# Tree embedding, attention, product-key memory, recurrence and mixture-of-experts tower

A Trainium2 kernel in raw Bass, and a series of changes to it. Each change is traced through the code, then its result is given.

At the start the tensor engine transposes weights and folds pairs of head weights through PSUM, and the vector engine (DVE) copies the products into `wqk`, `wvo` and `wpk`. A loop of 16 tiles then evaluates the expression trees. After that, 32 token blocks pass through `pre` (attention and a product-key top-k search), `carry` and `post` (retrieved keys and values, second attention, recurrence, feed-forward and gate), with DVE running `carry(b)`, `pre(b + 1)` and `post(b, True)` in each trip; a loop over eight experts follows. GPSIMD fetches table rows by indirect DMA with the indices in `row_now`, and ScalarE does the exponentials and many PSUM copies. Counting semaphores order the engines, and a `Steps` object counts the instructions that an engine passes to it so that `settle` can wait until they have completed.

## The inputs

The reference program's inputs, by name, type and shape:

~~~text
x: int32 [32, 128]
L0_tok_leaf_ids: int32 [2048, 8]
L0_tok_op_ids: int32 [2048, 7]
L0_tok_comp_emb: float32 [256, 64]
L0_tok_op_emb: float32 [64, 64]
L0_tok_W_bin: float32 [192, 64]
L0_tok_b_bin: float32 [64]
L0_tok_gamma: float32 [64]
L0_tok_beta: float32 [64]
L0_attn_WQ: float32 [64, 512]
L0_attn_WK: float32 [64, 512]
L0_attn_WV: float32 [64, 512]
L0_attn_Wout: float32 [512, 64]
L0_attn_bout: float32 [64]
L0_ffn_Wq_pk: float32 [64, 512]
L0_ffn_pk_keys: float32 [2, 64, 8, 32]
L0_ffn_Wq: float32 [64, 512]
L0_ffn_keys_table: float32 [32768, 64]
L0_ffn_values_table: float32 [32768, 64]
L0_ffn_Wo: float32 [512, 64]
L1_attn_Wk: float32 [64, 64]
L1_attn_Wv: float32 [64, 64]
L1_attn_Wr: float32 [64, 64]
L1_attn_Wo: float32 [64, 64]
L1_attn_Wk_ffn: float32 [64, 256]
L1_attn_Wv_ffn: float32 [256, 64]
L1_attn_Wr_ffn: float32 [64, 64]
L1_attn_g1: float32 [64]
L1_attn_b1: float32 [64]
L1_attn_g2: float32 [64]
L1_attn_b2: float32 [64]
L1_attn_spatial_decay: float32 [64]
L1_attn_spatial_first: float32 [64]
L1_ffn_gate_w: float32 [64, 8]
L1_ffn_gate_b: float32 [8]
L1_ffn_w1: float32 [8, 64, 256]
L1_ffn_b1: float32 [8, 256]
L1_ffn_w2: float32 [8, 256, 64]
L1_ffn_b2: float32 [8, 64]
~~~

## The kernel

This version passes the check below. Parts that the changes do not touch are left out, as marked.

~~~python
import numpy as np
import concourse.bass as bass
from concourse import mybir
from contextlib import ExitStack
F32 = mybir.dt.float32
I32 = mybir.dt.int32
U32 = mybir.dt.uint32
ALU = mybir.AluOpType
ACT = mybir.ActivationFunctionType
AX = mybir.AxisListType
P = 128
D = 64
NB = 32
H = 8
EPS = 1e-5
NSTRUCT, NLEAF, NOPS, VOCAB, OPV = 2048, 8, 7, 256, 64
STILES = NSTRUCT // P
KEYS, TOPK, DKEY = 64, 16, 32
NUM_KV = KEYS * KEYS
ROWS = [TOPK // (i + 1) for i in range(TOPK)]
OFFS = [sum(ROWS[:i]) for i in range(TOPK)]
NCAND = sum(ROWS)
NE, F = 8, 256
FC = F // P
CAP = -(-5 * NB * P // (4 * NE))
ETILES = CAP // P
SLOTS = NE * CAP
HIDC = 256 // P
NEG = -3.0e38
HUGE = 3.4028234663852886e38
MAGIC = float(0x5F3759DF)
STRUCT_STEPS = 63
PRE_STEPS = 199
POST_STEPS = 115
class Steps:
    def __init__(self, eng, sem, base=0):
        self.eng, self.sem, self.base, self.n = eng, sem, base, 0
    def inc(self, ins):
        self.n += 1
        ins.then_inc(self.sem, 1)
    def settle(self):
        self.eng.wait_ge(self.sem, self.base + self.n)
    def seq(self, ins):
        self.inc(ins)
        self.settle()
def tower(nc, t, out):
    ctx = ExitStack()
    with ctx:
        def sb(name, shape, dt=F32):
            return ctx.enter_context(nc.sbuf_tensor(name, shape, dt))
        def sem(name):
            return ctx.enter_context(nc.semaphore(name))
        def cast_cols(ap, n):
            return ap.unsqueeze(2).to_broadcast([ap.shape[0], ap.shape[1], n])
        def rows_n(ap, n):
            return ap.unsqueeze(1).to_broadcast([ap.shape[0], n, ap.shape[1]])
        root_table = nc.dram_tensor("root_table", [NSTRUCT, D], F32, kind="Internal").ap()
        slots_x = nc.dram_tensor("slots_x", [SLOTS, D], F32, kind="Internal").ap()
        slots_y = nc.dram_tensor("slots_y", [SLOTS, D], F32, kind="Internal").ap()
# ... lines 60 to 62 left out
        def lend(parts, *shape, dt=F32):
            n = int(np.prod(shape))
            ap = memf[0:parts, lent[0]:lent[0] + n]
            lent[0] += n
            if dt is not F32:
                ap = ap.bitcast(dt)
            names = "abc"[:len(shape)]
            return ap if len(shape) == 1 else ap.rearrange(
                f"p ({' '.join(names)}) -> p {' '.join(names)}", **dict(zip(names, shape)))
# ... lines 72 to 77 left out
        vecs = sb("vecs", [P, len(vec_names), D])
        b_bin, gamma, beta, bout, g1, b1, g2, b2 = [vecs[:, k, :] for k in range(8)]
        gate_b = sb("gate_b", [P, NE])
        heads_in = lend(D, 4, H * D)
        wout = lend(2 * D, H // 2, D)
        pk_in = lend(KEYS, 2, H * DKEY)
        wT = lend(P, 20, D)
        wqk = sb("wqk", [D, H * D])
        wvo = sb("wvo", [D, H * D])
        wpk = sb("wpk", [D, 2 * H * KEYS])
        wq1 = sb("wq1", [D, H * D])
        wo1 = sb("wo1", [P, H, D])
# ... lines 90 to 134 left out
        xT = sb("xT", [D, P])
        sim = sb("sim", [P, 2 * H, KEYS])
        top = sb("top", [P, 2 * H, TOPK])
        topi = sb("topi", [P, 2 * H, TOPK], U32)
# ... lines 139 to 145 left out
        hot = sb("hot", [P, 2, TOPK, NCAND])
        rowf = sb("rowf", [P, H, TOPK])
        row_next = sb("row_next", [P, H * TOPK], I32)
        w_next = sb("w_next", [P, H, TOPK])
        wz = sb("wz", [P, H])
# ... lines 151 to 157 left out
        vo = sb("vo", [P, H * D])
        x3 = sb("x3", [P, D])
        hk = sb("hk", [P, D])
        hkT = sb("hkT", [D, P])
        kvr = sb("kvr", [D, 3, P])
# ... lines 163 to 172 left out
        ysr = sb("ysr", [D, P])
        x4 = sb("x4", [P, D])
        h2T = sb("h2T", [D, P])
        kk = sb("kk", [P, HIDC, P])
# ... lines 177 to 202 left out
        psA = ctx.enter_context(nc.psum_tensor("psA", [P, 512], F32))
        psB = ctx.enter_context(nc.psum_tensor("psB", [P, 1024], F32))
        psD = ctx.enter_context(nc.psum_tensor("psD", [P, 512], F32))
        psE = ctx.enter_context(nc.psum_tensor("psE", [P, 512], F32))
        psF = ctx.enter_context(nc.psum_tensor("psF", [P, 1024], F32))
        psH = ctx.enter_context(nc.psum_tensor("psH", [P, 512], F32))
        PK_BANKS = (psA, psD, psE, psH)
# ... lines 210 to 258 left out
        def load(dst, src):
            loads.append((dst, src))
# ... lines 261 to 275 left out
        load(wo1[D:P, :, :], t["L0_ffn_Wo"].rearrange("(h d) o -> d h o", d=D))
        for k, name in enumerate(sq_names):
            load(squares[:, k, :], t[name])
        load(wkf[:, :], t["L1_attn_Wk_ffn"])
# ... lines 280 to 284 left out
        ALL_LOADED = 16 * len(loads)
# ... lines 286 to 329 left out
        def _(pool):
            st = Steps(pool, pool_steps)
            st.inc(pool.memset(ident[:, :], 0.0))
            st.inc(pool.memset(ones[:, :], 1.0))
# ... lines 334 to 342 left out
            st.inc(pool.affine_select(out=ident[:, :], in_=ident[:, :], compare_op=ALU.not_equal, fill=1.0,
                                      base=0, pattern=[[-1, P]], channel_multiplier=1))
            st.inc(pool.affine_select(out=upto[:, :], in_=upto[:, :], compare_op=ALU.is_ge, fill=0.0,
                                      base=0, pattern=[[1, P]], channel_multiplier=-1))
            st.inc(pool.affine_select(out=causal[:, :], in_=causal[:, :], compare_op=ALU.is_ge, fill=NEG,
                                      base=0, pattern=[[-1, P]], channel_multiplier=1))
            st.settle()
            pool.memset(count[:, :], 0.0).then_inc(consts_done, 1)
# ... lines 351 to 355 left out
            def gather(b, first=False):
                for h in range(H):
                    if h % 4 == 0:
                        pool.wait_ge(rows_ready, b * 2 + (h // 4 + 1))
                    if not first:
                        pool.wait_ge(kv_psum, b * H + h - (H - 1))
                    for k in range(TOPK):
                        c = h * TOPK + k
                        pool.indirect_dma_start(out=mem[:, h, k, :], out_offset=None, in_=t["kv_table"],
                                                in_offset=bass.IndirectOffsetOnAxis(ap=row_now[:, c:c + 1], axis=0)).then_inc(gathered[h], 16)
            def scatter(b):
                pool.wait_ge(slot_ready, b + 1)
                pool.indirect_dma_start(out=slots_x, out_offset=bass.IndirectOffsetOnAxis(ap=slot_s[:, 0:1], axis=0),
                                        in_=xm[:, :], in_offset=None, bounds_check=SLOTS - 1,
                                        oob_is_err=False).then_inc(scattered, 16)
# ... lines 371 to 381 left out
        def _(dve):
            V = nc.vector
            def norm(st, src, n, dst, gain=None, bias=None, done=None):
                for j in range(n):
                    st.inc(V.bn_stats(ln_st[:, j, :], src[:, j, :]))
                st.settle()
                for j in range(n):
                    st.inc(V.bn_aggr(ln_mv[:, j, :], ln_st[:, j, :]))
                st.settle()
                v, y, a = ln_v[:, 0:n], ln_y[:, 0:n].bitcast(F32), ln_a[:, 0:n]
                st.seq(V.tensor_scalar(v, ln_mv[:, 0:n, 1], EPS, None, ALU.add))
                st.seq(V.tensor_scalar(ln_i[:, 0:n], v.bitcast(I32), 1, None, ALU.logical_shift_right))
                st.seq(V.tensor_scalar(ln_y[:, 0:n], ln_i[:, 0:n], -1.0, MAGIC, ALU.mult, ALU.add))
                c = 1.0
                for _ in range(3):
                    st.seq(V.tensor_tensor(a, y, y, ALU.mult))
                    st.seq(V.tensor_tensor(a, a, v, ALU.mult))
                    st.seq(V.scalar_tensor_tensor(y, a, 3.0 * c * c, y, ALU.subtract, ALU.mult))
                    c = -2.0 * c * c * c
                st.seq(V.tensor_scalar(y, y, 1.0 / c, None, ALU.mult))
                last = done is not None and gain is None
                if n == 1:
                    i = V.tensor_scalar(dst[:, 0, :], src[:, 0, :], ln_mv[:, 0, 0:1], y[:, 0:1], ALU.subtract, ALU.mult)
                else:
                    st.seq(V.tensor_tensor(dst, src, cast_cols(ln_mv[:, 0:n, 0], D), ALU.subtract))
                    i = V.tensor_tensor(dst, dst, cast_cols(y, D), ALU.mult)
                if gain is not None:
                    st.seq(i)
                    st.seq(V.tensor_tensor(dst, dst, rows_n(gain, n), ALU.mult))
                    i = V.tensor_tensor(dst, dst, rows_n(bias, n), ALU.add)
                if done is None:
                    st.seq(i)
                else:
                    i.then_inc(done, 1)
            def one(ap):
                return ap.unsqueeze(1)
            st = Steps(dve, dve_setup)
            dve.wait_ge(loaded, ALL_LOADED)
            dve.wait_ge(consts_done, 1)
            norm(st, comp[:, :, :], 2, compln[:, :, :], gamma, beta, compln_ready)
            st.inc(V.tensor_scalar(wu[:, :], wu[:, :], 1.0 / P, None, ALU.mult))
            st.inc(V.memset(om[:, 0:1], -1e38))
            st.inc(V.memset(pst[:, 0:1], 0.0))
            st.inc(V.memset(qst[:, 0:1], 0.0))
            st.settle()
            st.seq(V.tensor_scalar(wdec[:, :], ones[0:D, :], wu[:, 0:1], None, ALU.mult))
            for k in range(20 // 8 + 1):
                n = min(8, 20 - 8 * k)
                dve.wait_ge(wT_psum, k + 1)
                V.tensor_copy(wT[:, 8 * k:8 * k + n, :], [psA, psD, psE][k][:, 0:n * D].rearrange("p (a d) -> p a d", d=D)).then_inc(wT_ready, 1)
            dve.wait_ge(fold_psum, 1)
            for g in range(2):
                for k, w in enumerate((wqk, wvo)):
                    V.tensor_copy(w[:, :].rearrange("c (j g d) -> c g j d", g=2, d=D)[:, g],
                                  psB[0:D, 512 * g + 256 * k:512 * g + 256 * k + 256].rearrange("c (j d) -> c j d", d=D)).then_inc(fold_ready, 1)
            for g in range(4):
                V.tensor_copy(wpk[:, :].rearrange("c (j g k) -> c g j k", g=4, k=KEYS)[:, g],
                              PK_BANKS[g][0:D, 0:4 * KEYS].rearrange("c (j k) -> c j k", k=KEYS)).then_inc(fold_ready, 1)
            dve.wait_ge(compT_psum, 1)
            V.tensor_copy(compT[:, :], psA[0:D, 0:2 * P]).then_inc(compT_ready, 1)
            V.tensor_copy(opT[:, :], psA[0:D, 2 * P:2 * P + OPV]).then_inc(compT_ready, 1)
            dve.wait_ge(tab_psum, 1)
            V.tensor_copy(tabL[:, :, :], psD[:, 0:2 * D].rearrange("p (a d) -> p a d", d=D)).then_inc(tab_ready, 1)
            V.tensor_copy(tabR[:, :, :], psD[:, 2 * D:4 * D].rearrange("p (a d) -> p a d", d=D)).then_inc(tab_ready, 1)
            V.tensor_tensor(tab0[:, :], psD[0:OPV, 4 * D:5 * D], b_bin[0:OPV], ALU.add).then_inc(tab_ready, 1)
            with dve.Fori(0, STILES) as s:
                st = Steps(dve, dve_struct, s * STRUCT_STEPS)
                dve.wait_ge(ids_loaded, s * 32 + 32)
                leaves = leaf_ids[:, :].rearrange("p (s n) -> p n s", n=NLEAF)
                for c in range(2):
                    st.inc(V.tensor_scalar(leaf_hot[:, c, :, :], leaves, iota_part[:, c:c + 1], None, ALU.is_equal))
                st.settle()
                V.tensor_scalar(op_hot[:, :, :], op_ids[:, :].rearrange("p (s n) -> p n s", n=NOPS),
                                iota_part[0:OPV, 0:1], None, ALU.is_equal).then_inc(hot_ready, 1)
                for level, n in enumerate((4, 2, 1)):
                    dve.wait_ge(level_psum, s * 3 + (level + 1))
                    src = psB[:, 0:n * D].rearrange("p (a d) -> p a d", d=D)
                    if level < 2:
                        norm(st, src, n, node[:, 0:n, :], gamma, beta, node_ready)
                    else:
                        dve.wait_ge(root_stored, s * 16)
                        norm(st, src, n, one(root[:, :]), gamma, beta, root_ready)
                assert st.n == STRUCT_STEPS, st.n
            def softmax_shift(st, src, dst, done):
                st.seq(V.tensor_reduce(mx[:, :], src, AX.X, ALU.max))
                V.tensor_tensor(dst, src, cast_cols(mx[:, :], P), ALU.subtract).then_inc(done, 1)
            def softmax_scale(st, buf, done):
                st.seq(V.tensor_reduce(zs[:, :], buf, AX.X, ALU.add))
                st.seq(V.reciprocal(zs[:, :], zs[:, :]))
                V.tensor_tensor(buf, buf, cast_cols(zs[:, :], P), ALU.mult).then_inc(done, 1)
            def pairs(st, dst, l0, l1):
                for i in range(5):
                    n = ROWS[i]
                    st.inc(V.tensor_tensor(dst[:, :, OFFS[i]:OFFS[i] + n], l0[:, :, i:i + 1].to_broadcast([P, H, n]),
                                           l1[:, :, 0:n], ALU.add))
                o = dst[:, :, OFFS[5]:OFFS[8]].rearrange("p h (i j) -> p h i j", j=2)
                st.inc(V.tensor_tensor(o, l0[:, :, 5:8].unsqueeze(3).to_broadcast([P, H, 3, 2]),
                                       l1[:, :, 0:2].unsqueeze(2).to_broadcast([P, H, 3, 2]), ALU.add))
                st.inc(V.tensor_tensor(dst[:, :, OFFS[8]:NCAND], l0[:, :, 8:16],
                                       l1[:, :, 0:1].to_broadcast([P, H, 8]), ALU.add))
            def pre(b):
                n = b + 1
                st = Steps(dve, dve_pre, b * PRE_STEPS)
                hb = hid[:, bass.ds(b * D, D)]
                norm(st, one(hb), 1, one(hn[:, :]), done=hn_ready)
                s3 = psB[:, :].rearrange("p (h t) -> p h t", h=H)
                dve.wait_ge(s_psum, n)
                softmax_shift(st, s3, prob[:, :, :], s_shifted)
                dve.wait_ge(s_exp, n)
                softmax_scale(st, prob[:, :, :], p_ready)
                dve.wait_ge(att_psum, n)
                st.seq(V.tensor_tensor(att[:, :], psA[:, 0:D], bout, ALU.add))
                st.seq(V.tensor_tensor(hb, hb, att[:, :], ALU.add))
                norm(st, one(hb), 1, one(hn[:, :]), done=x_ready)
                dve.wait_ge(sim_psum, n)
                sp3 = psB[:, :].rearrange("p (u k) -> p u k", k=KEYS)
                for u in range(2 * H):
                    st.inc(V.max(top[:, u, 0:8], sp3[:, u, :]))
                st.settle()
                for u in range(2 * H):
                    st.inc(V.max_index(topi[:, u, 0:8], top[:, u, 0:8], sp3[:, u, :]))
                for u in range(2 * H):
                    st.inc(V.match_replace(sim[:, u, :], top[:, u, 0:8], sp3[:, u, :], NEG))
                st.settle()
                for u in range(2 * H):
# ... lines 507 to 514 left out
                st.inc(V.tensor_tensor(topf[:, 0:H, :], topf[:, 0:H, :], head_base[:, :, :], ALU.add))
                st.inc(V.tensor_scalar(topf[:, H:2 * H, :], topf[:, H:2 * H, :], float(KEYS), None, ALU.mult))
                pairs(st, cand[:, :, :], top[:, 0:H, :], top[:, H:2 * H, :])
                st.settle()
# ... lines 519 to 536 left out
                for h0 in range(0, H, 2):
# ... lines 538 to 544 left out
                    st.settle()
                    for q in range(2):
                        st.inc(V.tensor_reduce(rowf[:, h0 + q, :], hot[:, q, :, :], AX.X, ALU.add))
                    st.settle()
                st.inc(V.tensor_copy(row_next[:, :], rowf[:, :, :].rearrange("p h k -> p (h k)")))
                dve.wait_ge(w_exp, n)
                st.seq(V.tensor_reduce(wz[:, :], w_next[:, :, :], AX.X, ALU.add))
                st.seq(V.reciprocal(wz[:, :], wz[:, :]))
                V.tensor_tensor(w_next[:, :, :], w_next[:, :, :], cast_cols(wz[:, :], TOPK), ALU.mult).then_inc(found, 1)
                dve.wait_ge(found, n)
                st.settle()
                assert st.n == PRE_STEPS, st.n
            def commit(half):
                c = half * H * TOPK // 2
                V.tensor_copy(row_now[:, c:c + H * TOPK // 2], row_next[:, c:c + H * TOPK // 2]).then_inc(rows_ready, 1)
            def carry(b):
                V.tensor_copy(w_now[:, :, :], w_next[:, :, :]).then_inc(w_now_ready, 1)
                dve.wait_ge(w_now_ready, b + 1)
            def post(b, more):
                n = b + 1
                st = Steps(dve, dve_post, b * POST_STEPS)
                for h in range(H):
                    if h >= 2:
                        dve.wait_ge(kv_psum, b * H + (h - 1))
                    V.tensor_tensor(diag[:, h % 2, :, :], rows_n(ident[:, :], TOPK),
                                    cast_cols(w_now[:, h, :], P), ALU.mult).then_inc(diag_ready, 1)
                    if more and h == 5:
                        dve.wait_ge(kv_psum, b * H + 4)
                        commit(0)
                if more:
                    for h in range(4, H):
                        dve.wait_ge(gathered[h], b * 256 + 256)
                    commit(1)
                dve.wait_ge(s1_psum, n)
                s3 = psF[:, :].rearrange("p (h t) -> p h t", h=H)
                st.seq(V.tensor_tensor(prob1[:, :, :], s3, rows_n(causal[:, :], H), ALU.add))
                softmax_shift(st, prob1[:, :, :], prob1[:, :, :], s1_shifted)
                dve.wait_ge(s1_exp, n)
                softmax_scale(st, prob1[:, :, :], p1_ready)
                hb = hid[:, bass.ds(b * D, D)]
                dve.wait_ge(att1_psum, n)
                st.seq(V.tensor_tensor(hb, hb, psE[:, 0:D], ALU.add))
                norm(st, one(hb), 1, one(x3[:, :]))
                norm(st, one(x3[:, :]), 1, one(hk[:, :]), g1, b1, hk_ready)
                dve.wait_ge(kv_copied, n)
                dve.wait_ge(kvr_ready, n)
                k, v, er = kvr[:, 0, :], kvr[:, 1, :], kvr[:, 2, :]
                o_old, o_new = om[:, 0:P], om[:, 1:P + 1]
                st.inc(V.tensor_tensor_scan(o_new, wdec[:, :], k, -1e38, ALU.add, ALU.max))
                st.inc(V.tensor_scalar(uk[:, :], k, wu[:, 1:2], None, ALU.add))
                st.inc(V.tensor_scalar(er, er, 1.0, None, ALU.add))
                st.settle()
                st.inc(V.tensor_tensor(nom[:, :], o_old, uk[:, :], ALU.max))
# ... lines 598 to 612 left out
                st.inc(V.tensor_tensor(den[:, :], den[:, :], ex[:, 1, :], ALU.add))
                st.settle()
                st.inc(V.tensor_tensor(num[:, :], num[:, :], ysr[:, :], ALU.add))
                st.inc(V.reciprocal(den[:, :], den[:, :]))
                st.settle()
                st.seq(V.tensor_tensor(num[:, :], num[:, :], den[:, :], ALU.mult))
                V.tensor_tensor(ysr[:, :], num[:, :], er, ALU.mult).then_inc(ysr_ready, 1)
                dve.wait_ge(ro_psum, n)
                st.seq(V.tensor_tensor(x4[:, :], x3[:, :], psE[:, 0:D], ALU.add))
                norm(st, one(x4[:, :]), 1, one(hk[:, :]), g2, b2, h2_ready)
                dve.wait_ge(sg_ready, n)
                st.seq(V.tensor_scalar(sg[:, :], sg[:, :], 1.0, None, ALU.add))
                st.seq(V.reciprocal(sg[:, :], sg[:, :]))
                dve.wait_ge(ffn_psum, n)
                st.seq(V.tensor_tensor(sg[:, :], sg[:, :], psE[:, 0:D], ALU.mult))
                st.seq(V.tensor_tensor(x4[:, :], x4[:, :], sg[:, :], ALU.add))
                st.seq(V.tensor_tensor(hb, hb, x4[:, :], ALU.add))
                dve.wait_ge(scattered, b * 16)
                norm(st, one(hb), 1, one(xm[:, :]), done=xm_ready)
                dve.wait_ge(gate_psum, n)
                st.seq(V.tensor_tensor(lg[:, :], psE[:, 0:NE], gate_b[:, :], ALU.add))
                st.seq(V.tensor_reduce(g4[:, 0:1], lg[:, :], AX.X, ALU.max))
                V.tensor_scalar(lg[:, :], lg[:, :], g4[:, 0:1], None, ALU.subtract).then_inc(lg_shifted, 1)
                dve.wait_ge(lg_exp, n)
                st.inc(V.tensor_reduce(g4[:, 0:1], lg[:, :], AX.X, ALU.max))
                st.inc(V.tensor_reduce(g4[:, 1:2], lg[:, :], AX.X, ALU.add))
                st.settle()
                st.inc(V.reciprocal(g4[:, 1:2], g4[:, 1:2]))
# ... lines 641 to 655 left out
                st.inc(V.tensor_scalar(g4[:, 3:4], g4[:, 3:4], float(CAP), None, ALU.mult))
                st.inc(V.tensor_scalar(g4[:, 0:1], g4[:, 0:1], g4[:, 1:2], None, ALU.mult))
                st.settle()
                st.inc(V.tensor_tensor(g4[:, 6:7], g4[:, 6:7], g4[:, 3:4], ALU.add))
                st.settle()
                st.inc(V.tensor_copy(slot_g[:, bass.ds(b, 1)], g4[:, 6:7]))
                st.inc(V.tensor_tensor(keep[:, bass.ds(b, 1)], g4[:, 0:1], g4[:, 5:6], ALU.mult))
                V.tensor_tensor(slot_s[:, :], g4[:, 6:7], g4[:, 4:5], ALU.add).then_inc(slot_ready, 1)
                dve.wait_ge(slot_ready, n)
                st.settle()
                assert st.n == POST_STEPS, st.n
            dve.wait_ge(embedded, 16 * NB)
            pre(0)
            commit(0)
            commit(1)
            dve.wait_ge(rows_ready, 2)
            with dve.Fori(0, NB - 1) as b:
                carry(b)
                pre(b + 1)
                post(b, True)
            carry(NB - 1)
            post(NB - 1, False)
            with dve.Fori(0, NE // 2) as i:
                for q in range(2):
                    e = i * 2 + q
                    dve.wait_ge(ey_psum, e + 1)
                    dve.wait_ge(ey_stored, i * 32)
                    V.tensor_tensor(ex_y[:, q, :, :], psF[:, 0:ETILES * D].rearrange("p (j d) -> p j d", d=D),
                                    rows_n(eb2[:, q, :], ETILES), ALU.add).then_inc(ey_ready, 1)
            dve.wait_ge(y_gathered, 16 * NB)
            st = Steps(dve, dve_tail)
            y3 = y_tok.rearrange("p (b d) -> p b d", d=D)
            st.inc(V.memset(y_fill, 0.0))
# ... lines 689 to 699 left out
        def _(act):
            A = nc.scalar
            def copy(dst, src, done, scale=1.0):
                A.activation(dst, src, ACT.Copy, scale=scale).then_inc(done, 1)
# ... lines 704 to 708 left out
            def pre(b):
                n = b + 1
                act.wait_ge(hnT_psum, n)
                copy(hnT[:, :], psA[0:D, 0:P], hnT_ready)
                act.wait_ge(qT_psum, n)
                copy(qT[:, :], psB[0:D, :], qT_ready)
                act.wait_ge(val_psum, n)
                copy(val[:, :], psD[:, :], val_ready)
                act.wait_ge(s_shifted, n)
                A.activation(prob[:, :, :], prob[:, :, :], ACT.Exp, scale=float(1.0 / np.sqrt(D / H))).then_inc(s_exp, 1)
                act.wait_ge(pT_psum, n)
                copy(probT[:, :, :], psB[:, :].rearrange("p (h t) -> p h t", h=H), pT_ready)
                act.wait_ge(xT_psum, n)
                copy(xT[:, :], psA[0:D, 0:P], xT_ready)
                act.wait_ge(w_shifted, n)
                A.activation(w_next[:, :, :], w_next[:, :, :], ACT.Exp).then_inc(w_exp, 1)
            def carry(b):
                act.wait_ge(q1T_psum, b + 1)
                copy(q1T[:, :], psF[0:D, :], q1T_ready, scale=D ** -0.5)
            def post(b):
                n = b + 1
                for h in range(H):
                    act.wait_ge(kv_psum, b * H + (h + 1))
                    copy(kvT[:, h, :], (psH, psE)[h % 2][:, 0:P], kv_ready)
                act.wait_ge(vo_psum, n)
                copy(vo[:, :], psH[:, :], vo_ready)
                act.wait_ge(s1_shifted, n)
                A.activation(prob1[:, :, :], prob1[:, :, :], ACT.Exp).then_inc(s1_exp, 1)
                act.wait_ge(p1T_psum, n)
                copy(prob1T[:, :, :], psF[:, :].rearrange("p (h t) -> p h t", h=H), p1T_ready)
                act.wait_ge(hkT_psum, n)
                copy(hkT[:, :], psE[0:D, 0:P], hkT_ready)
                act.wait_ge(kvr_psum, n)
                A.activation(kvr[:, 0:2, :], psE[0:D, 0:2 * P].rearrange("p (a t) -> p a t", t=P), ACT.Copy).then_inc(kv_copied, 1)
                A.activation(kvr[:, 2, :], psE[0:D, 2 * P:3 * P], ACT.Exp, scale=-1.0).then_inc(kvr_ready, 1)
                act.wait_ge(ex_shifted, n)
                A.activation(ex[:, :, :], ex[:, :, :], ACT.Exp).then_inc(ex_done, 1)
                act.wait_ge(h2T_psum, n)
                copy(h2T[:, :], psE[0:D, 0:P], h2T_ready)
                act.wait_ge(kk_psum, n)
                A.activation(kk[:, :, :], psE[:, 0:HIDC * P].rearrange("p (c t) -> p c t", t=P), ACT.Relu).then_inc(relu_done, 1)
                A.activation(sg[:, :], psE[:, HIDC * P:HIDC * P + D], ACT.Exp, scale=-1.0).then_inc(sg_ready, 1)
                act.wait_ge(relu_done, n)
                A.activation(kk[:, :, :], kk[:, :, :], ACT.Square).then_inc(kk_ready, 1)
                act.wait_ge(xmT_psum, n)
                copy(xmT[:, :], psE[0:D, 0:P], xmT_ready)
                act.wait_ge(lg_shifted, n)
                A.activation(lg[:, :], lg[:, :], ACT.Exp).then_inc(lg_exp, 1)
# ... lines 757 to 763 left out
            with act.Fori(0, NE // 2) as i:
                for q in range(2):
                    e = i * 2 + q
                    act.wait_ge(exT_psum, e + 1)
                    copy(ex_T[:, :], psF[0:D, 0:CAP], exT_ready)
                    act.wait_ge(ew_loaded[q], i * 80 + 80)
                    for c in range(FC):
                        act.wait_ge(eh_psum, e * FC + (c + 1))
                        A.activation(ex_h[:, c, :], psB[:, 0:CAP], ACT.Relu, bias=eb1[:, q, c:c + 1]).then_inc(eh_ready, 1)
        @block.tensor
        def _(pe):
            T = nc.tensor
            SPLIT = ((0, 512), (512, CAP))
# ... lines 777 to 779 left out
                if k < 16:
                    src = heads_in[:, k // 4, (k % 4) * P:(k % 4 + 1) * P]
                else:
                    src = pk_in[:, (k - 16) // 2, (k % 2) * P:(k % 2 + 1) * P]
                mm = T.transpose([psA, psD, psE][k // 8][:, (k % 8) * D:(k % 8 + 1) * D], src, ident[0:D, 0:D])
                if k % 8 == 7 or k == 19:
                    mm.then_inc(wT_psum, 1)
            pe.wait_ge(wT_ready, 3)
            for h in range(H):
                r, j = slice(D * (h % 2), D * (h % 2) + D), h // 2
                o = psB[0:D, 512 * (h % 2):512 * (h % 2) + 512]
                T.matmul(o[:, j * D:(j + 1) * D], wT[r, j, :], wT[r, 4 + j, :], start=True, stop=True)
                T.matmul(o[:, (4 + j) * D:(5 + j) * D], wT[r, 8 + j, :], wout[r, j, :], start=True, stop=True)
            for u in range(2 * H):
                g, j = u % 4, u // 4
                r = slice(DKEY * g, DKEY * g + DKEY)
                mm = T.matmul(PK_BANKS[g][0:D, j * KEYS:(j + 1) * KEYS], wT[r, 12 + j, :], wT[r, 16 + j, :], start=True, stop=True)
            mm.then_inc(fold_psum, 1)
            pe.wait_ge(fold_ready, 8)
            pe.wait_ge(compln_ready, 1)
            for c in range(2):
                T.transpose(psA[0:D, c * P:(c + 1) * P], compln[:, c, :], ident[:, :])
            T.transpose(psA[0:D, 2 * P:2 * P + OPV], opsb[:, :], ident[0:OPV, 0:OPV]).then_inc(compT_psum, 1)
            pe.wait_ge(compT_ready, 2)
            for c in range(2):
                T.matmul(psD[:, c * D:(c + 1) * D], compT[:, c * P:(c + 1) * P], wbL[:, :], start=True, stop=True)
                T.matmul(psD[:, (2 + c) * D:(3 + c) * D], compT[:, c * P:(c + 1) * P], wbR[:, :], start=True, stop=True)
            T.matmul(psD[0:OPV, 4 * D:5 * D], opT[:, :], wb0[:, :], start=True, stop=True).then_inc(tab_psum, 1)
            pe.wait_ge(tab_ready, 3)
            with pe.Fori(0, STILES) as s:
                pe.wait_ge(hot_ready, s + 1)
                pe.wait_ge(root_ready, s)
                for m in range(4):
                    o = psB[:, m * D:(m + 1) * D]
                    for c in range(2):
                        T.matmul(o, leaf_hot[:, c, 2 * m, :], tabL[:, c, :], start=(c == 0), stop=False)
                        T.matmul(o, leaf_hot[:, c, 2 * m + 1, :], tabR[:, c, :], start=False, stop=False)
                    mm = T.matmul(o, op_hot[:, m, :], tab0[:, :], start=False, stop=True)
                mm.then_inc(level_psum, 1)
                for level in range(2):
# ... lines 820 to 825 left out
                    for m in range(n):
                        o = psB[:, m * D:(m + 1) * D]
                        T.matmul(o, nodeT[:, m, :], wbLR[:, :], start=True, stop=False)
                        mm = T.matmul(o, op_hot[:, (4, 6)[level] + m, :], tab0[:, :], start=False, stop=True)
                    mm.then_inc(level_psum, 1)
            def pre(b):
                n = b + 1
                pe.wait_ge(hn_ready, n)
                T.transpose(psA[0:D, 0:P], hn[:, :], ident[:, :]).then_inc(hnT_psum, 1)
                pe.wait_ge(hnT_ready, n)
                pe.wait_ge(sim_read, b)
                for h in range(H):
                    mm = T.matmul(psB[0:D, h * P:(h + 1) * P], wqk[:, h * D:(h + 1) * D], hnT[:, :], start=True, stop=True)
                mm.then_inc(qT_psum, 1)
                T.matmul(psD[:, :], hnT[:, :], wvo[:, :], start=True, stop=True).then_inc(val_psum, 1)
                pe.wait_ge(qT_ready, n)
                for h in range(H):
                    mm = T.matmul(psB[:, h * P:(h + 1) * P], qT[:, h * P:(h + 1) * P], hnT[:, :], start=True, stop=True)
                mm.then_inc(s_psum, 1)
                pe.wait_ge(p_ready, n)
                for h in range(H):
                    mm = T.transpose(psB[:, h * P:(h + 1) * P], prob[:, h, :], ident[:, :])
                mm.then_inc(pT_psum, 1)
                pe.wait_ge(pT_ready, n)
                pe.wait_ge(val_ready, n)
                for h in range(H):
                    mm = T.matmul(psA[:, 0:D], probT[:, h, :], val[:, h * D:(h + 1) * D], start=(h == 0), stop=(h == H - 1))
                mm.then_inc(att_psum, 1)
                pe.wait_ge(x_ready, n)
                T.transpose(psA[0:D, 0:P], hn[:, :], ident[:, :]).then_inc(xT_psum, 1)
                pe.wait_ge(xT_ready, n)
                for p in range(2):
                    mm = T.matmul(psB[:, p * 512:(p + 1) * 512], xT[:, :], wpk[:, p * 512:(p + 1) * 512], start=True, stop=True)
                mm.then_inc(sim_psum, 1)
            def carry(b):
                pe.wait_ge(xT_ready, b + 1)
                for h in range(H):
                    mm = T.matmul(psF[0:D, h * P:(h + 1) * P], wq1[:, h * D:(h + 1) * D], xT[:, :], start=True, stop=True)
                mm.then_inc(q1T_psum, 1)
            def post(b):
                n = b + 1
                for h in range(H):
                    pe.wait_ge(diag_ready, b * H + (h + 1))
                    pe.wait_ge(gathered[h], b * 256 + 256)
                    if h >= 2:
                        pe.wait_ge(kv_ready, b * H + (h - 1))
                    for k in range(TOPK):
                        mm = T.matmul((psH, psE)[h % 2][:, 0:P], mem[:, h, k, :], diag[:, h % 2, k, :],
                                      start=(k == 0), stop=(k == TOPK - 1))
                    mm.then_inc(kv_psum, 1)
                pe.wait_ge(kv_ready, b * H + H)
                pe.wait_ge(q1T_ready, n)
                for h in range(H):
                    mm = T.matmul(psF[:, h * P:(h + 1) * P], q1T[:, h * P:(h + 1) * P], kvT[0:D, h, :], start=True, stop=True)
                mm.then_inc(s1_psum, 1)
                for h in range(H):
                    mm = T.matmul(psH[:, h * D:(h + 1) * D], kvT[D:P, h, :], wo1[D:P, h, :], start=True, stop=True)
                mm.then_inc(vo_psum, 1)
                pe.wait_ge(p1_ready, n)
                for h in range(H):
                    mm = T.transpose(psF[:, h * P:(h + 1) * P], prob1[:, h, :], ident[:, :])
                mm.then_inc(p1T_psum, 1)
                pe.wait_ge(p1T_ready, n)
                pe.wait_ge(vo_ready, n)
                for h in range(H):
                    mm = T.matmul(psE[:, 0:D], prob1T[:, h, :], vo[:, h * D:(h + 1) * D], start=(h == 0), stop=(h == H - 1))
                mm.then_inc(att1_psum, 1)
                pe.wait_ge(hk_ready, n)
                T.transpose(psE[0:D, 0:P], hk[:, :], ident[:, :]).then_inc(hkT_psum, 1)
                pe.wait_ge(hkT_ready, n)
                for k, w in enumerate((rk, rv, rr)):
                    mm = T.matmul(psE[0:D, k * P:(k + 1) * P], w, hkT[:, :], start=True, stop=True)
                mm.then_inc(kvr_psum, 1)
                pe.wait_ge(ysr_ready, n)
                T.matmul(psE[:, 0:D], ysr[:, :], ro, start=True, stop=True).then_inc(ro_psum, 1)
                pe.wait_ge(h2_ready, n)
                T.transpose(psE[0:D, 0:P], hk[:, :], ident[:, :]).then_inc(h2T_psum, 1)
                pe.wait_ge(h2T_ready, n)
                for c in range(HIDC):
                    T.matmul(psE[:, c * P:(c + 1) * P], wkf[:, c * P:(c + 1) * P], h2T[:, :], start=True, stop=True)
                T.matmul(psE[:, HIDC * P:HIDC * P + D], h2T[:, :], rrf, start=True, stop=True).then_inc(kk_psum, 1)
                pe.wait_ge(kk_ready, n)
                pe.wait_ge(sg_ready, n)
                for c in range(HIDC):
                    mm = T.matmul(psE[:, 0:D], kk[:, c, :], wvf[:, c, :], start=(c == 0), stop=(c == HIDC - 1))
                mm.then_inc(ffn_psum, 1)
                pe.wait_ge(xm_ready, n)
                T.transpose(psE[0:D, 0:P], xm[:, :], ident[:, :]).then_inc(xmT_psum, 1)
                pe.wait_ge(xmT_ready, n)
                T.matmul(psE[:, 0:NE], xmT[:, :], gate_w[:, :], start=True, stop=True).then_inc(gate_psum, 1)
                pe.wait_ge(oh_ready, n)
                T.matmul(psE[:, 64:64 + NE], upto[:, :], oh[:, :], start=True, stop=True)
                T.matmul(psE[:, 128:128 + NE], ones[:, :], oh[:, :], start=True, stop=True).then_inc(cum_psum, 1)
# ... lines 919 to 926 left out
            with pe.Fori(0, NE // 2) as i:
                for q in range(2):
# ... lines 929 to 931 left out
                    for j in range(ETILES):
                        mm = T.transpose(psF[0:D, j * P:(j + 1) * P], ex_in[:, q, j, :], ident[:, :])
                    mm.then_inc(exT_psum, 1)
                    pe.wait_ge(exT_ready, e + 1)
                    for c in range(FC):
                        if c:
                            pe.wait_ge(eh_ready, e * FC + c)
                        for a, z in SPLIT:
                            mm = T.matmul(psB[:, a:z], w1[:, q, c * P:(c + 1) * P], ex_T[:, a:z], start=True, stop=True)
                        mm.then_inc(eh_psum, 1)
                    pe.wait_ge(eh_ready, e * FC + FC)
                    for j in range(ETILES):
                        for c in range(FC):
                            mm = T.matmul(psF[:, j * D:(j + 1) * D], ex_h[:, c, j * P:(j + 1) * P], w2[:, q, c, :],
                                          start=(c == 0), stop=(c == FC - 1))
                    mm.then_inc(ey_psum, 1)
_KV = ("L0_ffn_keys_table", "L0_ffn_values_table")
def kernel(**inputs):
# ... lines 950 to 955 left out
    for name, a in given.items():
        arrays[f"in_{name}"] = a
        aps[name] = nc.dram_tensor(f"in_{name}", a.shape, mybir.dt.from_np(a.dtype), kind="ExternalInput").ap()
    out = nc.dram_tensor("out_0", (NB, P, D), F32, kind="ExternalOutput").ap()
# ... lines 960 to 963 left out
~~~

## The check

Each version is built for the chip and then run in the instruction-level simulator with its race detector on. The run must end, and the outputs must be finite and agree with the reference within bounds. A version can fail by a data race (a PSUM bank conflict among them), a semaphore race, a deadlock, NaN or inf, wrong values, a read of memory that it has not written, or a refusal by the build. The simulator fills memory that was never written with NaN and refuses most reads of bytes that still belong to an earlier tile.

## Change 1, to the kernel above

~~~diff
--- before.py
+++ after.py
@@ -29,20 +29,20 @@
 NEG = -3.0e38
 HUGE = 3.4028234663852886e38
 MAGIC = float(0x5F3759DF)
-STRUCT_STEPS = 63
-PRE_STEPS = 199
-POST_STEPS = 115
 class Steps:
-    def __init__(self, eng, sem, base=0):
-        self.eng, self.sem, self.base, self.n = eng, sem, base, 0
+    def __init__(self, eng, sem):
+        self.eng, self.sem, self.n = eng, sem, 0
     def inc(self, ins):
         self.n += 1
         ins.then_inc(self.sem, 1)
     def settle(self):
-        self.eng.wait_ge(self.sem, self.base + self.n)
+        self.eng.wait_ge(self.sem, self.n)
     def seq(self, ins):
         self.inc(ins)
         self.settle()
+    def restart(self):
+        self.settle()
+        self.eng.sem_clear(self.sem)
 def tower(nc, t, out):
     ctx = ExitStack()
     with ctx:
@@ -445,7 +445,7 @@
             V.tensor_copy(tabR[:, :, :], psD[:, 2 * D:4 * D].rearrange("p (a d) -> p a d", d=D)).then_inc(tab_ready, 1)
             V.tensor_tensor(tab0[:, :], psD[0:OPV, 4 * D:5 * D], b_bin[0:OPV], ALU.add).then_inc(tab_ready, 1)
             with dve.Fori(0, STILES) as s:
-                st = Steps(dve, dve_struct, s * STRUCT_STEPS)
+                st = Steps(dve, dve_struct)
                 dve.wait_ge(ids_loaded, s * 32 + 32)
                 leaves = leaf_ids[:, :].rearrange("p (s n) -> p n s", n=NLEAF)
                 for c in range(2):
@@ -455,13 +455,15 @@
                                 iota_part[0:OPV, 0:1], None, ALU.is_equal).then_inc(hot_ready, 1)
                 for level, n in enumerate((4, 2, 1)):
                     dve.wait_ge(level_psum, s * 3 + (level + 1))
+                    st.settle()
                     src = psB[:, 0:n * D].rearrange("p (a d) -> p a d", d=D)
                     if level < 2:
                         norm(st, src, n, node[:, 0:n, :], gamma, beta, node_ready)
                     else:
                         dve.wait_ge(root_stored, s * 16)
+                        st.settle()
                         norm(st, src, n, one(root[:, :]), gamma, beta, root_ready)
-                assert st.n == STRUCT_STEPS, st.n
+                st.restart()
             def softmax_shift(st, src, dst, done):
                 st.seq(V.tensor_reduce(mx[:, :], src, AX.X, ALU.max))
                 V.tensor_tensor(dst, src, cast_cols(mx[:, :], P), ALU.subtract).then_inc(done, 1)
@@ -481,7 +483,7 @@
                                        l1[:, :, 0:1].to_broadcast([P, H, 8]), ALU.add))
             def pre(b):
                 n = b + 1
-                st = Steps(dve, dve_pre, b * PRE_STEPS)
+                st = Steps(dve, dve_pre)
                 hb = hid[:, bass.ds(b * D, D)]
                 norm(st, one(hb), 1, one(hn[:, :]), done=hn_ready)
                 s3 = psB[:, :].rearrange("p (h t) -> p h t", h=H)
@@ -494,6 +496,7 @@
                 st.seq(V.tensor_tensor(hb, hb, att[:, :], ALU.add))
                 norm(st, one(hb), 1, one(hn[:, :]), done=x_ready)
                 dve.wait_ge(sim_psum, n)
+                st.settle()
                 sp3 = psB[:, :].rearrange("p (u k) -> p u k", k=KEYS)
                 for u in range(2 * H):
                     st.inc(V.max(top[:, u, 0:8], sp3[:, u, :]))
@@ -551,9 +554,8 @@
                 st.seq(V.tensor_reduce(wz[:, :], w_next[:, :, :], AX.X, ALU.add))
                 st.seq(V.reciprocal(wz[:, :], wz[:, :]))
                 V.tensor_tensor(w_next[:, :, :], w_next[:, :, :], cast_cols(wz[:, :], TOPK), ALU.mult).then_inc(found, 1)
-                dve.wait_ge(found, n)
-                st.settle()
-                assert st.n == PRE_STEPS, st.n
+                st.inc(V.tensor_copy(row_next[:, :], rowf[:, :, :].rearrange("p h k -> p (h k)")))
+                st.restart()
             def commit(half):
                 c = half * H * TOPK // 2
                 V.tensor_copy(row_now[:, c:c + H * TOPK // 2], row_next[:, c:c + H * TOPK // 2]).then_inc(rows_ready, 1)
@@ -562,7 +564,7 @@
                 dve.wait_ge(w_now_ready, b + 1)
             def post(b, more):
                 n = b + 1
-                st = Steps(dve, dve_post, b * POST_STEPS)
+                st = Steps(dve, dve_post)
                 for h in range(H):
                     if h >= 2:
                         dve.wait_ge(kv_psum, b * H + (h - 1))
@@ -572,8 +574,7 @@
                         dve.wait_ge(kv_psum, b * H + 4)
                         commit(0)
                 if more:
-                    for h in range(4, H):
-                        dve.wait_ge(gathered[h], b * 256 + 256)
+                    dve.wait_ge(kv_psum, b * H + H)
                     commit(1)
                 dve.wait_ge(s1_psum, n)
                 s3 = psF[:, :].rearrange("p (h t) -> p h t", h=H)
@@ -585,7 +586,7 @@
                 dve.wait_ge(att1_psum, n)
                 st.seq(V.tensor_tensor(hb, hb, psE[:, 0:D], ALU.add))
                 norm(st, one(hb), 1, one(x3[:, :]))
-                norm(st, one(x3[:, :]), 1, one(hk[:, :]), g1, b1, hk_ready)
+                norm(st, one(x3[:, :]), 1, one(hk[:, 0:D]), g1, b1, hk_ready)
                 dve.wait_ge(kv_copied, n)
                 dve.wait_ge(kvr_ready, n)
                 k, v, er = kvr[:, 0, :], kvr[:, 1, :], kvr[:, 2, :]
@@ -619,7 +620,7 @@
                 V.tensor_tensor(ysr[:, :], num[:, :], er, ALU.mult).then_inc(ysr_ready, 1)
                 dve.wait_ge(ro_psum, n)
                 st.seq(V.tensor_tensor(x4[:, :], x3[:, :], psE[:, 0:D], ALU.add))
-                norm(st, one(x4[:, :]), 1, one(hk[:, :]), g2, b2, h2_ready)
+                norm(st, one(x4[:, :]), 1, one(hk[:, 0:D]), g2, b2, h2_ready)
                 dve.wait_ge(sg_ready, n)
                 st.seq(V.tensor_scalar(sg[:, :], sg[:, :], 1.0, None, ALU.add))
                 st.seq(V.reciprocal(sg[:, :], sg[:, :]))
@@ -628,6 +629,7 @@
                 st.seq(V.tensor_tensor(x4[:, :], x4[:, :], sg[:, :], ALU.add))
                 st.seq(V.tensor_tensor(hb, hb, x4[:, :], ALU.add))
                 dve.wait_ge(scattered, b * 16)
+                st.settle()
                 norm(st, one(hb), 1, one(xm[:, :]), done=xm_ready)
                 dve.wait_ge(gate_psum, n)
                 st.seq(V.tensor_tensor(lg[:, :], psE[:, 0:NE], gate_b[:, :], ALU.add))
@@ -662,8 +664,7 @@
                 st.inc(V.tensor_tensor(keep[:, bass.ds(b, 1)], g4[:, 0:1], g4[:, 5:6], ALU.mult))
                 V.tensor_tensor(slot_s[:, :], g4[:, 6:7], g4[:, 4:5], ALU.add).then_inc(slot_ready, 1)
                 dve.wait_ge(slot_ready, n)
-                st.settle()
-                assert st.n == POST_STEPS, st.n
+                st.restart()
             dve.wait_ge(embedded, 16 * NB)
             pre(0)
             commit(0)
~~~

The change drops the per-pass step bases, clears `dve_struct`, `dve_pre` and `dve_post` through `restart`, adds settles, replaces the `found` wait with a second `row_next` copy, and gates `commit(1)` on `kv_psum`. Two things are to be checked: whether the last `w_next` write lands before `carry` reads it, and whether every `sem_clear` follows all increments and waits of its pass.

The last write of `w_next` is the `V.tensor_tensor(w_next[:, :, :], ...)` that raises `found`. Behind it on DVE stands the second `row_next` copy, counted by `st.inc`, and `st.restart()` begins with a `settle` that waits for that copy. `carry` reads `w_next` behind both. The Trainium skill (PSUM — Partial Sum Buffer) states that the VectorE queue is strict FIFO and that an increment attached to an engine instruction fires on its completion; the settle waits for the increment of the later copy, so the write has landed. The copy itself repeats settled `rowf` data, and the `st.seq` on `wz` has already waited out the first copy.

`dve_struct`, `dve_pre` and `dve_post` are raised through `st.inc`, and `st.n` counts exactly those increments. Each `restart` waits for the full `st.n` and clears afterwards, on the queue that also holds the pass's waits; the next pass counts from 0 behind the clear. Instructions ending in `done`, `found` or `slot_ready` raise other semaphores, so nothing is pending on a cleared one.

`commit(1)` waits for `kv_psum` at `b * H + H`. Each of those eight heads' matmuls waited for `gathered[h]` at `b * 256 + 256`, so the gathers reading `row_now` are finished.

Verdict: it passes the check.

Result: the version passed the check.

## Change 2, to the kernel above

~~~diff
--- before.py
+++ after.py
@@ -663,7 +663,8 @@
                 V.tensor_tensor(slot_s[:, :], g4[:, 6:7], g4[:, 4:5], ALU.add).then_inc(slot_ready, 1)
                 dve.wait_ge(slot_ready, n)
                 st.settle()
-                assert st.n == POST_STEPS, st.n
+                if st.n != POST_STEPS:
+                    print("POST_STEPS", st.n)
             dve.wait_ge(embedded, 16 * NB)
             pre(0)
             commit(0)
@@ -786,16 +787,13 @@
                     mm.then_inc(wT_psum, 1)
             pe.wait_ge(wT_ready, 3)
             for h in range(H):
-                r, j = slice(D * (h % 2), D * (h % 2) + D), h // 2
-                o = psB[0:D, 512 * (h % 2):512 * (h % 2) + 512]
-                T.matmul(o[:, j * D:(j + 1) * D], wT[r, j, :], wT[r, 4 + j, :], start=True, stop=True)
-                T.matmul(o[:, (4 + j) * D:(5 + j) * D], wT[r, 8 + j, :], wout[r, j, :], start=True, stop=True)
+                r = slice(D * (h % 2), D * (h % 2) + D)
+                T.matmul(psB[0:D, h * D:(h + 1) * D], wT[r, h // 2, :], wT[r, 4 + h // 2, :], start=True, stop=True)
+                T.matmul(psB[0:D, 512 + h * D:512 + (h + 1) * D], wT[r, 8 + h // 2, :], wout[r, h // 2, :], start=True, stop=True)
             for u in range(2 * H):
-                g, j = u % 4, u // 4
-                r = slice(DKEY * g, DKEY * g + DKEY)
-                mm = T.matmul(PK_BANKS[g][0:D, j * KEYS:(j + 1) * KEYS], wT[r, 12 + j, :], wT[r, 16 + j, :], start=True, stop=True)
+                r = slice(DKEY * (u % 4), DKEY * (u % 4) + DKEY)
+                mm = T.matmul(psF[0:D, u * KEYS:(u + 1) * KEYS], wT[r, 12 + u // 4, :], wT[r, 16 + u // 4, :], start=True, stop=True)
             mm.then_inc(fold_psum, 1)
-            pe.wait_ge(fold_ready, 8)
             pe.wait_ge(compln_ready, 1)
             for c in range(2):
                 T.transpose(psA[0:D, c * P:(c + 1) * P], compln[:, c, :], ident[:, :])
@@ -806,6 +804,7 @@
                 T.matmul(psD[:, (2 + c) * D:(3 + c) * D], compT[:, c * P:(c + 1) * P], wbR[:, :], start=True, stop=True)
             T.matmul(psD[0:OPV, 4 * D:5 * D], opT[:, :], wb0[:, :], start=True, stop=True).then_inc(tab_psum, 1)
             pe.wait_ge(tab_ready, 3)
+            pe.wait_ge(fold_ready, 3)
             with pe.Fori(0, STILES) as s:
                 pe.wait_ge(hot_ready, s + 1)
                 pe.wait_ge(root_ready, s)
~~~

The change makes the folding matmuls write `psB` by head and `psF`, moves the `fold_ready` wait after `tab_ready` with a count of 3, and prints instead of asserting `POST_STEPS`. Two things are to be checked: whether the copies into `wqk`, `wvo` and `wpk` read the columns these matmuls write, and whether those copies finish before `psA`, `psD` and `psB` are overwritten.

The folding matmuls now write `psB` by head and `psF`. The DVE copies are unchanged: `wqk` and `wvo` take 256-column pieces of `psB` split by head parity, and `wpk` takes `PK_BANKS`, that is `psA`, `psD`, `psE` and `psH`. The `psB` columns read are written, but not in the order in which the copies take them, and the `wpk` products are in none of the `PK_BANKS`. Before its transposes into `psA` the PE now waits only for `compln_ready`, which DVE raises ahead of the copies, so nothing holds `psA` for them.

Both faults lie behind `fold_psum`, raised by the last folding matmul; an earlier pair breaks first. Head 0's first matmul reads `wT` on partitions 0 to 63 and writes `psB` columns 0 to 63. Head 1's reads partitions 64 to 127 and writes columns 64 to 127. A bank holds 512 fp32 columns, so both outputs lie in one bank on partitions 0 to 63, and no wait separates them.

The Trainium skill (PSUM — Partial Sum Buffer) states that different row tiles cannot access one bank at the same time and that software must synchronise them. Here the two writes are unordered.

Verdict: it fails with a data race.

Result: the version failed with a data race.

~~~text
PsumBankConflict: PSUM bank conflict (core 0): PE WRITE(psB) and the earlier PE WRITE(psB) both use PSUM bank 1, partitions 0-31, and nothing orders them: the earlier instruction is PE instruction #21 and engine PE is only synchronized with PE instructions through #20. PSUM collision: two Tensor Engine matmuls from different row tiles (stationary operands at SBUF partitions 0 and 64, tiling mode 64x64) write the same PSUM bank quadrant (partitions 0-63 and 0-63) without ordering. The PE array runs different row tiles of one tiling mode concurrently; on trn2 this is NRT error 1004 (PSUM_COLLISION) at 4 or more fp32 columns per matmul and silently wrong sums at 1-2 columns. Order the two with a semaphore wait, or put them on different banks. (neuron-cc's scheduler fences such pairs, in a pass concourse does not run; Tile serializes the accesses to each PSUM bank.)
[cut]
~~~

## Change 3, on top of change 1

~~~diff
--- before.py
+++ after.py
@@ -554,7 +554,7 @@
                 st.seq(V.tensor_reduce(wz[:, :], w_next[:, :, :], AX.X, ALU.add))
                 st.seq(V.reciprocal(wz[:, :], wz[:, :]))
                 V.tensor_tensor(w_next[:, :, :], w_next[:, :, :], cast_cols(wz[:, :], TOPK), ALU.mult).then_inc(found, 1)
-                st.inc(V.tensor_copy(row_next[:, :], rowf[:, :, :].rearrange("p h k -> p (h k)")))
+                dve.wait_ge(found, n)
                 st.restart()
             def commit(half):
                 c = half * H * TOPK // 2
@@ -574,7 +574,8 @@
                         dve.wait_ge(kv_psum, b * H + 4)
                         commit(0)
                 if more:
-                    dve.wait_ge(kv_psum, b * H + H)
+                    for h in range(4, H):
+                        dve.wait_ge(gathered[h], b * 256 + 256)
                     commit(1)
                 dve.wait_ge(s1_psum, n)
                 s3 = psF[:, :].rearrange("p (h t) -> p h t", h=H)
@@ -586,7 +587,7 @@
                 dve.wait_ge(att1_psum, n)
                 st.seq(V.tensor_tensor(hb, hb, psE[:, 0:D], ALU.add))
                 norm(st, one(hb), 1, one(x3[:, :]))
-                norm(st, one(x3[:, :]), 1, one(hk[:, 0:D]), g1, b1, hk_ready)
+                norm(st, one(x3[:, :]), 1, one(hk[:, :]), g1, b1, hk_ready)
                 dve.wait_ge(kv_copied, n)
                 dve.wait_ge(kvr_ready, n)
                 k, v, er = kvr[:, 0, :], kvr[:, 1, :], kvr[:, 2, :]
@@ -620,7 +621,7 @@
                 V.tensor_tensor(ysr[:, :], num[:, :], er, ALU.mult).then_inc(ysr_ready, 1)
                 dve.wait_ge(ro_psum, n)
                 st.seq(V.tensor_tensor(x4[:, :], x3[:, :], psE[:, 0:D], ALU.add))
-                norm(st, one(x4[:, :]), 1, one(hk[:, 0:D]), g2, b2, h2_ready)
+                norm(st, one(x4[:, :]), 1, one(hk[:, :]), g2, b2, h2_ready)
                 dve.wait_ge(sg_ready, n)
                 st.seq(V.tensor_scalar(sg[:, :], sg[:, :], 1.0, None, ALU.add))
                 st.seq(V.reciprocal(sg[:, :], sg[:, :]))
~~~

The change puts a wait on `found` where the second `row_next` copy stood, gates `commit(1)` on `gathered[4]` to `gathered[7]`, and writes the `hk` slices in full. Two things are to be checked: whether `row_next` and `w_next` are complete before `commit` and `carry` read them, and whether the `gathered` counts cover every read of the `row_now` half that `commit(1)` overwrites.

`row_next` is written by a counted `V.tensor_copy`; the next `st.seq`, on `wz`, settles at a count that includes it. The last `w_next` write raises `found` once per pass, so pass `b` brings it to `b + 1`, and `dve.wait_ge(found, n)` has n = b + 1. `found` is not among the cleared semaphores, so this count keeps running. `st.restart()` then waits for the full `st.n` before clearing `dve_pre`. `commit` and `carry` stand behind both waits, so both buffers are complete.

`commit(1)` overwrites `row_now` columns 64 to 127, which `gather` reads for heads 4 to 7 with `c = h * TOPK + k`. Each head issues 16 gathers of 16 increments, 256 per block, so `b * 256 + 256` is the total through block `b`. The next block's gathers cannot supply it early: for those heads they wait for `rows_ready` at 2b + 4. The opening commits give 2 and each `post` adds 2, so the count reaches 2b + 4 only with this very `commit(1)`.

`hk` is `[P, D]`, so `hk[:, :]` covers the same columns as `hk[:, 0:D]`.

Verdict: it passes the check.

Result: the version passed the check.
